# A change to a kernel

A Trainium2 kernel in raw Bass. Each change is traced through the code before it is run; then its result is given, and at the end why.

## The inputs

The reference program's inputs, by name, type and shape:

~~~text
x: float32 [16, 128, 128]
ctx_1024: float32 [16, 128, 128]
g_xattn: float32 [4]
g_ffn: float32 [4]
L0_xattn_W_proj: float32 [128, 128]
L0_xattn_b_proj: float32 [128]
L0_ffn_Wg: float32 [128, 8]
L0_ffn_W1: float32 [8, 128, 256]
L0_ffn_W2: float32 [8, 128, 256]
L0_ffn_W3: float32 [8, 256, 128]
L1_xattn_gamma_x: float32 [128]
L1_xattn_beta_x: float32 [128]
L1_xattn_gamma_l: float32 [128]
L1_xattn_beta_l: float32 [128]
L1_xattn_Wq: float32 [128, 512]
L1_xattn_Wkv: float32 [128, 1024]
L1_xattn_Wo: float32 [512, 128]
L1_ffn_router_w: float32 [16, 128]
L1_ffn_router_bias: float32 [16]
L1_ffn_up_proj: float32 [16, 128, 64]
L1_ffn_gate_proj: float32 [16, 128, 64]
L1_ffn_down_proj: float32 [16, 64, 128]
L1_ffn_sh_gate: float32 [128, 128]
L1_ffn_sh_up: float32 [128, 128]
L1_ffn_sh_down: float32 [128, 128]
L2_xattn_W_q: float32 [128, 128]
L2_xattn_b_q: float32 [128]
L2_xattn_W_k: float32 [128, 128]
L2_xattn_b_k: float32 [128]
L2_xattn_W_v: float32 [128, 128]
L2_xattn_b_v: float32 [128]
L2_xattn_W_out: float32 [128, 128]
L2_xattn_b_out: float32 [128]
L2_ffn_W_r: float32 [128, 128]
L2_ffn_W_k: float32 [128, 128]
L2_ffn_W_v: float32 [128, 128]
L2_ffn_mu_r: float32 [128]
L2_ffn_mu_k: float32 [128]
L3_xattn_Wq: float32 [128, 128]
L3_xattn_bq: float32 [128]
L3_xattn_Wk: float32 [128, 128]
L3_xattn_bk: float32 [128]
L3_xattn_Wv: float32 [128, 128]
L3_xattn_bv: float32 [128]
L3_xattn_Wo: float32 [128, 128]
L3_xattn_bo: float32 [128]
L3_ffn_Wr: float32 [8, 128]
L3_ffn_W1: float32 [8, 512, 128]
L3_ffn_b1: float32 [8, 512]
L3_ffn_W2: float32 [8, 128, 512]
L3_ffn_b2: float32 [8, 128]
~~~

## The kernel

This version passes the check below. Parts that the changes do not touch are left out, as marked.

~~~python
import concourse.bass as bass
from concourse import mybir
from contextlib import ExitStack
import numpy as np
FP32 = mybir.dt.float32
BF16 = mybir.dt.bfloat16
FP32R = mybir.dt.float32r
U32 = mybir.dt.uint32
I32 = mybir.dt.int32
ALU = mybir.AluOpType
ACT = mybir.ActivationFunctionType
AX = mybir.AxisListType
B, T, D = 16, 128, 128
EPS = 1e-5
# ... lines 15 to 26 left out
SHARE = B * T
REGIONS = (E0 + 1, E1 + 1)
LINE = D + 4
RING = 8
LINES = 6
# ... lines 32 to 47 left out
def views(tile, parts):
    at, out = 0, {}
# ... lines 50 to 58 left out
def at(tile, b):
    if isinstance(b, int):
        return tile[:, b, :]
    return tile[:, bass.ds(b, 1), :].rearrange("p o n -> p (o n)")
def wait(eng, sem, value):
    if not isinstance(value, int) or value > 0:
        eng.wait_ge(sem, value)
def wait_apart(eng, k, sem, value):
    wait(eng, sem, value)
    if not isinstance(value, int):
        eng.sem_inc(k.passed, 1)
def walk(eng, stages):
    lags = [lag for _, lag in stages]
    for t in range(min(lags), max(lags) + B):
        for stage, lag in stages:
            if 0 <= t - lag < B:
                stage(t - lag, (t - lag) % 2)
def keep_warm(nc, k, bank, columns, times=1):
    for _ in range(times):
        nc.tensor.matmul(k.bank[:, bank, 0:columns], k.c["ident"], k.consts_t[:, 0:columns], start=True, stop=True)
# ... lines 79 to 82 left out
    s.raw_stats, s.stats, s.var_eps, s.rstd = sems.new(prefix, "raw_stats stats var_eps rstd")
    return s
class Sublayer:
    def __init__(self, nc, core):
        self.nc, self.core, self.held, self.following, self.cleared = nc, core, [], [], False
    def new(self, prefix, text, following=False):
        made = [self.nc.alloc_semaphore(f"{prefix}_{name}") for name in text.split()]
        if following:
            self.following += made
        else:
            self.held += made
        return made
# ... lines 95 to 109 left out
def set_up(nc, ctx, k, a):
    def sb(name, shape, dt=FP32):
        return ctx.enter_context(nc.sbuf_tensor(name, shape, dt))
# ... lines 113 to 155 left out
    k.half = sb("half_and_eps", [128, 2])
    k.logits = sb("logits", [128, B, E1])
    k.shares = sb("expert_shares", [128, 2, B])
# ... lines 159 to 162 left out
    k.small = sb("small", [128, 256])
# ... lines 164 to 186 left out
def layer_norm_steps(nc, k, sem, st, mv, rstd, twice=False):
    def statistics(dve, src, s, n, used):
# ... lines 189 to 191 left out
        nc.vector.bn_aggr(mv[:, s, :], st[:, s, :]).then_inc(sem.stats, 1)
    def deviation(pool, s, n):
        wait(pool, sem.stats, n)
        if twice:
            nc.gpsimd.tensor_scalar(rstd[:, s, 0:1], mv[:, s, 1:2], 1.0 + EPS, EPS * EPS, ALU.mult,
                                    ALU.add).then_inc(sem.var_eps, 1)
        else:
            nc.gpsimd.tensor_tensor(rstd[:, s, 0:1], mv[:, s, 1:2], k.half[:, 1:2], ALU.add).then_inc(sem.var_eps, 1)
        wait(pool, sem.var_eps, n)
        nc.gpsimd.tensor_tensor(rstd[:, s, 1:2], rstd[:, s, 0:1], k.half[:, 0:1], ALU.pow).then_inc(sem.rstd, 1)
    def normalise(dve, dst, src, s, n):
        wait(dve, sem.rstd, n)
        return nc.vector.tensor_scalar(dst, src, mv[:, s, 0:1], rstd[:, s, 1:2], ALU.subtract, ALU.mult)
    return statistics, deviation, normalise
def routing_steps(nc, k, s, ld, n, layer):
    def choose(dve, b):
        wait(dve, s.logits_out, b + 1)
        nc.vector.max(k.top8[:, b, :], k.logits[:, b, 0:n]).then_inc(s.top, 1)
        wait(dve, s.top, b + 1)
        nc.vector.max_index(k.topi[:, b, :], k.top8[:, b, :], k.logits[:, b, 0:n]).then_inc(s.top_index, 1)
# ... lines 212 to 216 left out
    def place(dve, b, ranks):
        wait(dve, s.ranked, b + 1)
        wait(dve, s.slots, b)
        nc.vector.tensor_tensor(k.prod[:, :, 0:n], k.pick[:, b % 2, :, 0:n], over(ranks, 2, 1),
                                ALU.mult).then_inc(s.picked, 1)
        wait(dve, s.picked, b + 1)
        with nc.allow_low_precision(reason="one term of each sum is not zero, a whole number under 2**24"):
            nc.vector.tensor_reduce(k.slots[:, b, :], k.prod[:, :, 0:n], AX.X, ALU.add).then_inc(s.slots, 1)
    def rank(pe, b, ranks):
        wait(pe, s.pick, b + 1)
        wait(pe, s.marked, 2)
        wait(pe, s.counted, b)
        wait(pe, s.picked, b)
        nc.tensor.matmul(ranks, k.ones[:, 0, :], k.hist[:, 0, 0:n], start=True, stop=False)
        nc.tensor.matmul(ranks, k.ones[:, 0, :], k.hist[:, 1, 0:n], start=False, stop=False)
        nc.tensor.matmul(ranks, k.ones[:, 1, :], k.pick[:, b % 2, 0, 0:n], start=False, stop=False)
        nc.tensor.matmul(ranks, k.ones[:, 1, :], k.pick[:, b % 2, 1, 0:n], start=False, stop=True).then_inc(s.ranked, 1)
    def begin(pool):
        nc.gpsimd.iota(k.hist[:, 0, 0:n], [[SHARE // T, n]], base=0, channel_multiplier=0,
                       allow_small_or_imprecise_dtypes=True).then_inc(s.marked, 1)
        nc.gpsimd.memset(k.hist[:, 1, 0:n], 0.0).then_inc(s.marked, 1)
        if layer == 2:
            nc.gpsimd.iota(k.marks[:, :, :], [[2 * T, B], [1, 2]], base=TAGS, channel_multiplier=2,
                           allow_small_or_imprecise_dtypes=True).then_inc(s.marked, 1)
        pool.wait_ge(s.marked, 3 if layer == 2 else 2)
    def count(pool, b):
        wait(pool, s.ranked, b + 1)
        nc.gpsimd.tensor_tensor(k.hist[:, :, 0:n], k.hist[:, :, 0:n], k.pick[:, b % 2, :, 0:n],
                                ALU.add).then_inc(s.counted, 1)
    def mark(pool, b):
        wait(pool, ld.sent[b % LINES], lines_sent(layer, b))
# ... lines 248 to 256 stand in the diff
    return choose, place, rank, begin, count, mark, send
ROUTING = "top top_index pick picked slots ranked counted marked tagged"
def routing_names(sems, prefix, s):
    (s.top, s.top_index, s.pick, s.picked, s.slots, s.ranked, s.counted, s.marked, s.tagged) = sems.new(prefix, ROUTING)
def line_free(dve, s, ld, layer, b):
    wait(dve, s.xT2, b + 1 - LINES)
    wait(dve, ld.sent[b % LINES], lines_sent(layer, b))
def blocks_stored(layers, slot):
    return 16 * sum((2 * SHARE // T + n - 1 - slot + RING - 1) // RING for n in (E0, E1)[:layers])
def late_steps(nc, k, s, ld, layer):
    def fetch(pool, b):
        if b == 0:
            for slot in range(RING):
                pool.wait_ge(ld.stored[slot], blocks_stored(layer + 1, slot))
        wait(pool, s.late, b - 1)
        for j in range(2):
            nc.gpsimd.indirect_dma_start(k.late[:, b % 2, j, :], None, k.regions[layer],
                                         bass.IndirectOffsetOnAxis(k.slots[:, b, j:j + 1], 0)).then_inc(ld.late[b % 2], 16)
    def add_late(dve, b):
        wait(dve, ld.late[b % 2], 32 * (B // 2 * layer + b // 2 + 1))
        for j in range(2):
            wait(dve, s.half, b + 1) if j else None
            nc.vector.scalar_tensor_tensor(k.x[:, b, :], k.late[:, b % 2, j, 0:D], k.shares[:, j, b:b + 1], k.x[:, b, :],
                                           ALU.mult, ALU.add).then_inc(s.late if j else s.half, 1)
        wait(dve, s.late, b + 1)
    return fetch, add_late
def lines_sent(layer, b):
    return 32 * ((B - b % LINES + LINES - 1) // LINES * layer + b // LINES)
def norm_scratch(tile, at_):
    st = split(tile[:, at_:at_ + 12], 6)
    mv = split(tile[:, at_ + 12:at_ + 16], 2)
    rstd = split(tile[:, at_ + 16:at_ + 20], 2)
    return st, mv, rstd
# ... lines 290 to 375 left out
        for n, first in enumerate((0, L1D)):
# ... lines 377 to 384 left out
def small_head_attention(nc, sems, k, tag, src, masked, project, w_out, tg, tgb, w_gate, n_gate, ld, a, following=None):
# ... lines 386 to 393 left out
    MA, MB, PT = 6, 7, 4
# ... lines 395 to 403 left out
    xh2 = split(w[:, 4864:5120], D)
# ... lines 405 to 408 left out
    first = norm_scratch(k.small, 64)
# ... lines 410 to 421 left out
        s.half, s.late = sems.new(tag, "half late")
# ... lines 423 to 428 left out
    with nc.Block() as block:
        @block.sync
        def _(sp):
            sems.clear_last(sp)
            if not project:
                first_load.sync(sp)
                half = SHARE // 128 * LINE // 2
# ... lines 436 to 457 left out
        def _(pe):
            def scores(first):
                def stage(b, sl):
                    wait(pe, s.q, b + 1)
                    wait(pe, s.keys, b + 1)
                    wait(pe, s.shifted, b * 2 + (first // 2 - 1))
                    if masked and b == 0 and first == 0:
                        pe.wait_ge(s.masked, 2)
                    for g in range(first, first + 2):
                        rows_ = slice(32 * g, 32 * g + 32)
                        last = nc.tensor.matmul(bank[:, g, :], qT[rows_, sl, :],
                                                kx[rows_, sl, :, :].rearrange("p j t -> p (j t)"),
                                                start=True, stop=not masked)
                    if masked:
                        for g in range(first, first + 2):
                            for near, far in ((0, WINDOW), (WINDOW, 0)):
                                rows_ = slice(near, near + WINDOW)
                                last = nc.tensor.matmul(split(bank[rows_, g, :], T)[:, :, far:far + WINDOW],
                                                        k.maskb[rows_, near:near + WINDOW],
                                                        split(k.maskb[rows_, 128:], T)[:, :, far:far + WINDOW],
                                                        start=False, stop=True)
                    last.then_inc(s.scores, 1)
                return stage
# ... lines 481 to 490 left out
            def probs(first):
                def stage(b, sl):
                    wait(pe, s.exp, b + 1)
                    for g in range(first, first + 2):
                        wait(pe, s.pT, b * NG + (g - 1))
                        if g == 0:
                            wait(pe, s.ots, b)
                        if not project and b == 0 and g == 0:
                            pe.wait_ge(s.ctxT, 4)
                        for j in range(HG):
                            h = g * HG + j
                            last = nc.tensor.transpose(bank[:, PT + g % 2, j * T:(j + 1) * T],
                                                       k.e[:, sl, h * T:(h + 1) * T], c["ident"])
                        last.then_inc(s.ptr, 1)
                return stage
# ... lines 506 to 508 left out
            def next_T(b, sl):
# ... lines 510 to 515 left out
            def ranks(b, sl):
# ... lines 517 to 520 left out
            def in_T(b, sl):
# ... lines 522 to 526 left out
            def pv(b, sl):
                wait(pe, s.pT, b * NG + NG)
                wait(pe, s.vpad, b + 1)
                for g in range(NG):
                    for j in range(HG):
                        h = g * HG + j
                        last = nc.tensor.matmul(bank[32 * j:32 * j + 32, PT, g * T:(g + 1) * T], vpad[:, sl, h, :],
                                                k.pT[:, h * T:(h + 1) * T], start=True, stop=True)
                last.then_inc(s.pv, 1)
# ... lines 536 to 543 left out
            def busy(b, sl):
                if b < 3:
                    first_load.keep_busy(pe, 1)
            def logits(b, sl):
# ... lines 548 to 571 left out
        def _(dve):
# ... lines 573 to 581 left out
            def maximum(half):
                def stage(b, sl):
                    wait(dve, s.scores, b * 2 + (half + 1))
                    nc.vector.tensor_reduce(mx[:, sl, 8 * half:8 * half + 8],
                                            bank[:, 2 * half:2 * half + 2, :].rearrange("p g (j t) -> p (g j) t", j=HG),
                                            AX.X, ALU.max).then_inc(s.max, 1)
                return stage
            def shift(half):
                def stage(b, sl):
                    wait(dve, s.max, b * 2 + (half + 1))
                    wait(dve, s.ptr, b * NG - NG)
                    nc.vector.tensor_tensor(split(k.e[:, sl, 1024 * half:1024 * half + 1024], T),
                                            bank[:, 2 * half:2 * half + 2, :].rearrange("p g (j t) -> p (g j) t", j=HG),
                                            over(mx[:, sl, 8 * half:8 * half + 8], T, 2), ALU.subtract).then_inc(s.shifted, 1)
# ... lines 596 to 603 left out
            def add(b, sl):
# ... lines 605 to 639 left out
        def _(pool):
            def dev_in(b, sl):
                dev1(pool, sl, b + 1)
            def bias(b, sl):
# ... lines 644 to 666 left out
            def sent(b, sl):
# ... lines 668 to 682 left out
        def _(act):
# ... lines 684 to 696 left out
            def next_T(b, sl):
# ... lines 698 to 700 left out
            def in_T(b, sl):
# ... lines 702 to 718 left out
            def logits(b, sl):
# ... lines 720 to 766 left out
def latent_attention(nc, sems, k, ld, following):
# ... lines 768 to 770 left out
     s.logits, s.inv, s.max, s.nmax, s.kept, s.halved) = sems.new("a1", """
# ... lines 772 to 774 left out
    MA, MB, PT = 6, 7, 4
# ... lines 776 to 788 left out
    sc, sl2, so = (norm_names(sems, "a1_" + n) for n in ("ctx", "lat", "out"))
# ... lines 790 to 792 left out
    s.half, s.late = sems.new("a1", "half late")
# ... lines 794 to 798 left out
    SCALE = L1D ** -0.5
# ... lines 800 to 802 left out
    with nc.Block() as block:
# ... lines 804 to 808 left out
        def _(pe):
            def in_T(b, sl):
# ... lines 811 to 815 left out
            def scores(group):
                def stage(b, sl):
                    wait(pe, s.q, b + 1)
                    wait(pe, s.k_ctx, b + 1)
                    wait(pe, s.k_lat, b + 1)
                    wait(pe, s.exp, L1H * b)
                    for dims in range(2):
                        for r in range(4):
                            rows_ = slice(32 * r, 32 * r + 32)
                            last = nc.tensor.matmul(bank[:, r, group * 256:group * 256 + 256],
                                                    qT[rows_, sl, 2 * dims + group, :], kT[rows_, sl, 2 * dims + group, :],
                                                    start=dims == 0, stop=dims == 1)
                    last.then_inc(s.scores, 1)
                return stage
            def project(weight, part, done, gate):
                def stage(b, sl):
                    gate(b)
                    for p in range(L1P):
                        last = nc.tensor.matmul(bank[:, MA, p * T:(p + 1) * T], by_half[weight][:, p * 128:(p + 1) * 128],
                                                kvT[:, sl, part * T:(part + 1) * T], start=True, stop=True)
                    last.then_inc(done, 1)
                return stage
            k_ctx = project("wk1", 0, s.k1, lambda b: wait(pe, s.kvT, b + 1))
            k_lat = project("wk1", 1, s.k3, lambda b: (wait(pe, s.t1, b + 1), wait(pe, s.t2, b + 1)))
            query = project("wq1", 1, s.q1, lambda b: wait(pe, s.k_lat, b + 1))
            def values(i):
                def stage(b, sl):
                    wait(pe, s.q, b + 1) if i == 0 else wait(pe, s.v, 2 * b + 1)
                    nc.tensor.matmul(bank[:, MA, :], kvT[:, sl, i * T:(i + 1) * T], k.w["wv1"], start=True,
                                     stop=True).then_inc(s.v1, 1)
                return stage
            def probs(g0):
                def stage(b, sl):
                    for g in range(g0, g0 + 2):
                        wait(pe, s.norm, b * L1H + 2 * g + 2)
                        wait(pe, s.pT, b * 4 + (g - 1))
                        if g == 0:
                            wait(pe, s.oT, b)
                        for j in range(4):
                            n = g * 4 + j
                            last = nc.tensor.transpose(bank[:, PT + g % 2, j * T:(j + 1) * T],
                                                       k.e[:, sl, n * T:(n + 1) * T], c["ident"])
                        last.then_inc(s.ptr, 1)
                return stage
            def pv(p0):
                def stage(b, sl):
                    pv_pairs(b, sl, p0)
                return stage
            def pv_pairs(b, sl, p0):
# ... lines 865 to 874 left out
                if p0:
                    last.then_inc(s.pv, 1)
            def out(b, sl):
# ... lines 878 to 881 left out
                for p in range(L1P):
                    last = nc.tensor.matmul(bank[:, MB, 0:D], oT[:, p * 128:(p + 1) * 128],
                                            k.w["wo1"][:, p * D:(p + 1) * D], start=p == 0, stop=p == L1P - 1)
                last.then_inc(s.out, 1)
            def next_T(b, sl):
                wait(pe, s.xh2, b + 1)
# ... lines 888 to 891 left out
                nc.tensor.transpose(bank[:, MB, 128:256], k.line[:, b % LINES, 0, 0:D], c["ident"]).then_inc(s.xT2, 1)
            def logits(b, sl):
                wait(pe, s.xs2, b + 1)
                wait(pe, s.logits_out, b)
                nc.tensor.matmul(bank[:, MB, 256:256 + E1], xs2[:, sl, :], k.w["wg1"], start=True,
                                 stop=True).then_inc(s.logits, 1)
            def ranks(b, sl):
                wait(pe, s.logits_out, min(b + 2, B))
                rank(pe, b, bank[:, MB, 320:320 + E1])
            def shared_gate(q):
                def stage(b, sl):
                    if b == B - 1:
                        then.shared_gate(pe, q)
                return stage
# ... lines 906 to 918 stand in the diff
            def normalise(b, sl):
                wait(dve, s.exp, L1H * b + L1H)
                nc.vector.reciprocal(inv[:, sl, :], sums[:, sl, :]).then_inc(s.inv, 1)
                wait(dve, s.inv, b + 1)
                for h in range(L1H):
                    part = k.e[:, sl, h * 256:(h + 1) * 256]
                    nc.vector.tensor_scalar(part, part, inv[:, sl, h:h + 1], None, ALU.mult).then_inc(s.norm, 1)
            def rope_cos(b, sl):
                wait(dve, s.k1, b + 1)
                wait(dve, s.k_ctx, b)
                nc.vector.tensor_tensor(split(t1, T), split(bank[:, MA, :], T), over(c["cos"], L1P, 1),
                                        ALU.mult).then_inc(s.t1, 1)
            def rope_sin(b, sl):
                wait(dve, s.k1, b + 1)
                wait(dve, s.k_ctx, b)
                nc.vector.tensor_tensor(split(t2, T), split(bank[:, MA, :], T), over(c["sin"], L1P, 1),
                                        ALU.mult).then_inc(s.t2, 1)
            def maximum(b, sl):
                wait(dve, s.scores, 2 * b + 2)
# ... lines 938 to 942 left out
            def values(b, sl):
                wait(dve, s.v1, 2 * b + 1)
                wait(dve, s.pv, b - 2)
                nc.vector.tensor_copy(v[b % 3][:, 0, :], bank[:, MA, :]).then_inc(s.v, 1)
            def add(b, sl):
                wait(dve, s.out, b + 1)
                wait(dve, s.lh, b + 1)
                nc.vector.scalar_tensor_tensor(at(k.x, b), bank[:, MB, 0:D], tg, at(k.x, b), ALU.mult,
                                               ALU.add).then_inc(s.added, 1)
            def stats_in(b, sl):
                add_late(dve, b)
                stats_l(dve, at(k.x, b), sl, b + 1, s.lh)
                stats_c(dve, at(k.ctx, b), sl, b + 1, s.ch)
            def norm_in(b, sl):
                wait(dve, s.inT, b - 1)
                norm_l(dve, lh[:, sl, :], at(k.x, b), sl, b + 1).then_inc(s.lh, 1)
                norm_c(dve, ch[:, sl, :], at(k.ctx, b), sl, b + 1).then_inc(s.ch, 1)
            def stats_out(b, sl):
                wait(dve, s.added, b + 1)
                stats_o(dve, at(k.x, b), sl, b + 1, s.xh2)
            def norm_out(b, sl):
                line_free(dve, s, ld, 1, b)
                norm_o(dve, k.line[:, b % LINES, :, 0:D], over(k.x[:, b, :], 2, 1), sl, b + 1).then_inc(s.xh2, 1)
            def chosen(b, sl):
                choose(dve, b)
            def placed(b, sl):
                place(dve, b, bank[:, MB, 320:320 + E1])
            def logits(b, sl):
                wait(dve, s.logits, b + 1)
                nc.vector.tensor_tensor(at(k.logits, b)[:, 0:E1], bank[:, MB, 256:256 + E1], k.rows["router_bias"],
                                        ALU.add).then_inc(s.logits_out, 1)
            add_bias(dve)
            walk(dve, [(normalise, 4), (rope_sin, 2), (rope_cos, 2), (norm_out, 6), (add, 5), (maximum, 3),
# ... lines 976 to 979 left out
        def _(pool):
# ... lines 981 to 985 left out
            def rope_add(b, sl):
                wait(pool, s.t1, b + 1)
                wait(pool, s.t2, b + 1)
                wait(pool, s.scores, 2 * (b - 1))
                now, turned = split(t1, T), split(t2, T)
                nc.gpsimd.tensor_tensor(kT[:, sl, 0:2, 0:T], now[:, 0:2, :], turned[:, 2:4, :], ALU.subtract)
                nc.gpsimd.tensor_tensor(kT[:, sl, 2:4, 0:T], now[:, 2:4, :], turned[:, 0:2, :], ALU.add).then_inc(s.k_ctx, 1)
# ... lines 993 to 998 left out
            def sent(b, sl):
# ... lines 1000 to 1008 left out
        def _(act):
            def in_T(b, sl):
# ... lines 1011 to 1016 left out
            def probs(g0):
                def stage(b, sl):
                    for g in range(g0, g0 + 2):
                        wait(act, s.ptr, b * 4 + (g + 1))
                        if g == 0:
                            wait(act, s.pv, b)
                        nc.scalar.activation(k.pT[:, g * 512:(g + 1) * 512], bank[:, PT + g % 2, :],
                                             ACT.Copy).then_inc(s.pT, 1)
                return stage
            def k_lat(b, sl):
                wait(act, s.k3, b + 1)
                wait(act, s.scores, 2 * (b - 1))
                nc.scalar.activation(kT[:, sl, :, T:2 * T], split(bank[:, MA, :], T), ACT.Copy).then_inc(s.k_lat, 1)
            def query(b, sl):
                wait(act, s.q1, b + 1)
                wait(act, s.scores, 2 * (b - 1))
                nc.scalar.activation(qT[:, sl, :, :], split(bank[:, MA, :], T), ACT.Copy).then_inc(s.q, 1)
            def exps(b, sl):
# ... lines 1035 to 1037 left out
                for h in range(L1H):
                    nc.scalar.activation(k.e[:, sl, h * 256:(h + 1) * 256],
                                         bank[:, h // 2, (h % 2) * 256:(h % 2) * 256 + 256], ACT.Exp,
                                         bias=nmx[:, sl, h:h + 1], scale=SCALE,
                                         accum_out=sums[:, sl, h:h + 1]).then_inc(s.exp, 1)
            def next_T(b, sl):
                wait(act, s.xT2, b + 1)
                wait(act, s.kept, b - 1)
                wait(act, s.logits, b - 1)
                nc.scalar.activation(xs2[:, sl, :], bank[:, MB, 128:256], ACT.Copy).then_inc(s.xs2, 1)
            def outputs(b, sl):
                wait(act, s.pv, b + 1)
                wait(act, s.out, b)
                nc.scalar.activation(oT, bank[:, PT, :], ACT.Copy).then_inc(s.oT, 1)
            def values(b, sl):
                wait(act, s.v1, 2 * b + 2)
                wait(act, s.pv, b - 2)
                nc.scalar.activation(v[b % 3][:, 1, :], bank[:, MA, :], ACT.Copy).then_inc(s.v, 1)
# ... lines 1056 to 1064 left out
            walk(act, [(in_T, 0), (outputs, 3), (probs(0), 2), (k_lat, 0), (probs(2), 2), (next_T, 4), (query, 0),
                       (exps, 1), (values, 0)])
            then.scalar(act)
def expert_layer(nc, sems, k, tag, a, ld, layer, n, hidden, gated, ups, downs, gate, loaded, routed, table_bank):
    shared = layer == 1
    biased = not gated
    narrow = layer == 1
    tile = expert_tiles(k, max(hidden, 128), n, biased)
    s = Semaphores()
    (s.sums, s.steps, s.share, s.share_exp, s.xT, s.xT_out, s.up, s.hidT, s.y, s.y_out) = sems.new(tag, """
        sums steps share share_exp xT xT_out up hidT y y_out""", True)
    if gated:
        s.act, = sems.new(tag, "act", True)
    s.copied, = sems.new(tag, "copied", True)
    if shared:
        s.sg, s.su, s.sgate, s.sh, s.sy, s.sadd, s.padded = sems.new(tag, "sg su sgate sh sy sadd padded", True)
    if layer == 2:
        (s.b2, s.to, s.scaled, s.summed, s.table) = sems.new(tag, "b2 to scaled summed table", True)
        both = sems.new(tag, "both0 both1 both2 both3 both4 both5 both6 both7", True)
    got, put = ld.got, ld.put
    got_from = [blocks_stored(layer, slot) for slot in range(RING)]
    bank, nb = k.bank, tile.blocks
    linear = layer < 2
    region = k.regions[layer % 2]
    stored_from = [blocks_stored(layer, slot) for slot in range(RING)]
    chunks = max(1, hidden // 128)
    hidden_ring = 3
    wide = 2 * hidden if gated else hidden
    down_at = wide if gated else 0
    row_i, off_up, off_own = k.rows_i[0:1, :], k.offs_i[0:1, 0, :], k.offs_i[0:1, 1, :]
    up_step = wide + chunks * D if gated else hidden
# ... lines 1096 to 1102 stand in the diff
    scaled = bank[:, :, 0:2 * D].rearrange("p q (j d) -> p q j d", j=2)
    why = "the table holds row numbers and offsets bounded by the number of experts"
    def registers(kind, ap, top):
        _, values = nc.values_load_multi_w_load_instructions(ap, engines=(kind,), min_val=0, max_val=top,
                                                             skip_runtime_bounds_check_because=why)
        return values
# ... lines 1109 to 1115 left out
    def sync(sp):
# ... lines 1117 to 1119 left out
        rows_ = list(registers(mybir.EngineType.SP, row_i[:, 0:8], REGIONS[layer % 2] * SHARE - T))
        for slot in range(LINES):
            sp.wait_ge(ld.sent[slot], lines_sent(layer + 1, slot))
        def load(m):
            if m > 0 and m % 8 == 0:
                c8 = min(8, nb - m)
                rows_.extend(registers(mybir.EngineType.SP, row_i[:, m:m + c8], REGIONS[layer % 2] * SHARE - T))
# ... lines 1127 to 1136 left out
        if layer == 2:
# ... lines 1138 to 1158 left out
    def shared_gate(pe, q):
        if q == 0:
            pe.wait_ge(loaded[0], loaded[1])
        pe.wait_ge(routed.kept, 4 * q + 4)
        if q > 1:
            pe.wait_ge(s.sgate, q - 1)
        shared_in(pe, q, "sh_gate", 0, s.sg)
    def shared_up(pe, q):
# ... lines 1167 to 1256 left out
    def copy_weights(engine, kind, copy, offs, unit):
        engine.wait_ge(loaded[0], loaded[1])
        def step(m):
            if m == len(offs):
                c8 = min(8, nb - m)
                table, top = (off_up, (n - 1) * up_step) if unit == 1 else (off_own, (n - 1) * PER)
# ... lines 1263 to 1270 left out
    def scalar(act):
# ... lines 1272 to 1336 left out
        if layer < 2:
            exp_gap(act)
        else:
            act.wait_ge(s.share, SHARE_ALL)
            for q in range(B // 2):
                act.wait_ge(both[q], 16)
                for j in range(2):
                    nc.scalar.activation(scaled[:, q, j, :], tile.both[:, 2 * q + 1, j, :], ACT.Copy,
                                         scale=k.shares[:, j, 2 * q + 1:2 * q + 2]).then_inc(s.scaled, 1)
    def vector(dve):
# ... lines 1347 to 1350 left out
        v.tensor_tensor(tile.over_limit, count_at.broadcast_to([n, SHARE // T]), k.limits[0:n, :], ALU.is_gt).then_inc(s.steps, 1)
        dve.wait_ge(s.steps, OVER)
        v.tensor_reduce(tile.need, tile.over_limit, AX.X, ALU.add).then_inc(s.steps, 1)
        dve.wait_ge(s.steps, NEED)
        v.tensor_scalar(tile.coef, tile.need, -float(T), float(SHARE), ALU.mult, ALU.add).then_inc(s.steps, 1)
# ... lines 1356 to 1358 left out
        v.tensor_tensor(tile.past, k.numbers[0:n, 0, 0:nb], end_at.broadcast_to([n, nb]), ALU.is_ge).then_inc(s.steps, 1)
        dve.wait_ge(s.sums, TABLE)
        v.tensor_tensor(k.rows_i[0:1, 0:nb], line_at, k.numbers[0:1, 1, 0:nb], ALU.add).then_inc(s.steps, 1)
# ... lines 1362 to 1383 left out
        assert shared_step[0] == SHARE_GAP
        def shares():
            dve.wait_ge(s.share_exp, 1)
            share(v.tensor_scalar(den, ex, 1.0, None, ALU.add))
            share(v.reciprocal(den, den))
# ... lines 1389 to 1396 stand in the diff
        def hidden_out(m):
            dve.wait_ge(s.act, m + 1)
            if m >= hidden_ring:
                dve.wait_ge(s.y, m - hidden_ring + 1)
            if narrow:
# ... lines 1402 to 1412 left out
        def result(m):
# ... lines 1414 to 1420 left out
                v.tensor_copy(tile.y[:, m % RING, :], bank[:, 6 + m % 2, 0:D]).then_inc(s.y_out, 1)
                return
            v.tensor_tensor(tile.y[:, m % RING, :], bank[:, 6 + m % 2, 0:D], tile.b2[:, bass.ds(offs[m] * (D // PER), D)],
                            ALU.add).then_inc(s.y_out, 1)
        if layer == 2:
# ... lines 1426 to 1431 stand in the diff
            if t < nb:
                if gated:
                    hidden_out(t)
                if not linear:
                    destination(t)
            if t >= 2:
                result(t - 2)
        if layer < 2:
            shares()
        else:
            for q in range(B // 2):
                own, other = k.x[:, 2 * q, :], k.x[:, 2 * q + 1, :]
                dve.wait_ge(both[q], 16)
                for j in range(2):
                    if j:
                        dve.wait_ge(s.summed, 4 * q + 1)
                    v.scalar_tensor_tensor(own, tile.both[:, 2 * q, j, :], k.shares[:, j, 2 * q:2 * q + 1], own,
                                           ALU.mult, ALU.add).then_inc(s.summed, 1)
# ... lines 1450 to 1452 left out
                    v.tensor_tensor(other, scaled[:, q, j, :], other, ALU.add).then_inc(s.summed, 1)
    def gpsimd(pool):
        if linear:
            for slot in range(LINES):
                pool.wait_ge(ld.sent[slot], lines_sent(layer + 1, slot))
# ... lines 1458 to 1477 left out
    programs.shared_gate, programs.shared_up = shared_gate, shared_up
    return programs
def receptance_layer(nc, sems, k):
    s = Semaphores()
    (s.xh, s.xs, s.xT, s.kr, s.rk, s.ka, s.tt, s.kv, s.cleared, s.sg, s.added, s.scaled) = sems.new("f2", """
# ... lines 1483 to 1489 left out
    stats, dev, norm = layer_norm_steps(nc, k, sn, *norm_scratch(k.small, 0))
    tg = k.tg[:, 6:7]
    with nc.Block() as block:
# ... lines 1493 to 1496 left out
        def _(pe):
            def in_T(b, sl):
# ... lines 1499 to 1514 left out
            def busy(b, sl):
                if b < 4:
                    keep_warm(nc, k, 6, 256)
# ... lines 1518 to 1520 left out
        def _(act):
# ... lines 1522 to 1525 left out
            def in_T(b, sl):
# ... lines 1527 to 1548 left out
        def _(dve):
            def stats_in(b, sl):
                stats(dve, at(k.x, b), sl, b + 1, s.xh)
            def norm_in(b, sl):
                wait(dve, s.xT, b - 1)
                norm(dve, xh[:, sl, :], at(k.x, b), sl, b + 1).then_inc(s.xh, 1)
# ... lines 1555 to 1559 left out
            def add(b, sl):
                wait(dve, s.tt, b + 1)
                wait(dve, s.xh, b + 1)
                nc.vector.scalar_tensor_tensor(at(k.x, b), tt[:, sl, :], tg, at(k.x, b), ALU.mult,
                                               ALU.add).then_inc(s.added, 1)
            walk(dve, [(add, 7), (gated, 6), (stats_in, 0), (norm_in, 1)])
def correlation_block(nc, sems, k, ld, scratch_g, scratch_c):
    s = Semaphores()
    (s.xh, s.xhT, s.xT, s.qk_out, s.qkv, s.g2, s.g, s.mean, s.m, s.all_mean, s.eq,
     s.eqT, s.eqT_out, s.rank, s.exT, s.exT_out, s.cr, s.pen, s.ex, s.biased, s.sent0, s.sent1,
     s.cr2, s.sent_c, s.step, s.vm, s.vs) = sems.new("c3", """
        xh xhT xT qk_out qkv g2 g mean m all_mean eq eqT eqT_out rank exT exT_out cr pen
        ex biased sent0 sent1 cr2 sent_c step vm vs""")
    skewed = sems.new("c3", "skew0 skew1 skew2 skew3")
# ... lines 1574 to 1590 left out
    stats, dev, norm = layer_norm_steps(nc, k, sn, *norm_scratch(k.small, 0))
    with nc.Block() as block:
        @block.tensor
        def _(pe):
            def in_T(b, sl):
# ... lines 1596 to 1602 left out
            def products(b, sl):
                wait(pe, s.qk_out, b + 1)
                wait(pe, s.g2, b - 1)
                nc.tensor.matmul(bank[:, 4 + sl, 0:T], at(k.keys3, b), qT[:, sl, :], start=True, stop=True).then_inc(s.g, 1)
# ... lines 1607 to 1610 left out
            def mirror(q):
                for b in range(4 * q, 4 * q + 4):
                    last = nc.tensor.matmul(bank[:, q, (b % 4) * T:(b % 4 + 1) * T], c["mirror"], at(k.values3, b),
# ... lines 1614 to 1617 left out
                    pe.wait_ge(s.qk_out, B)
                if b >= B - 2:
                    mirror(b - (B - 2))
            def busy(b, sl):
                if b < 4:
# ... lines 1623 to 1645 stand in the diff
                wait(act, s.xT, b + 1)
                wait(act, s.qkv, b - 1)
                nc.scalar.activation(xhT[:, sl, :], bank[:, sl, 0:T], ACT.Copy).then_inc(s.xhT, 1)
            def qk(b, sl):
                wait(act, s.qkv, b + 1)
                wait(act, s.g, b - 1)
                nc.scalar.activation(qT[:, sl, :], bank[:, 2 + sl, 0:T], ACT.Identity, bias=cols["b3q"]).then_inc(s.qk_out, 1)
            walk(act, [(qk, 2), (in_T, 0)])
# ... lines 1654 to 1659 left out
            nc.scalar.activation(ex, tmp, ACT.Exp, bias=least[:, 0:1], scale=-1.0, accum_out=rs[:, 0:1]).then_inc(s.ex, 1)
# ... lines 1661 to 1665 left out
        def _(pool):
            def dev_in(b, sl):
                dev(pool, sl, b + 1)
            def bias(b, sl):
                wait(pool, s.xh, b + 1)
                nc.gpsimd.tensor_tensor(at(k.x, b), at(k.x, b), k.tgb[:, 2, :], ALU.add).then_inc(s.biased, 1)
            walk(pool, [(dev_in, 0), (bias, 2)])
        @block.sync
        def _(sp):
# ... lines 1675 to 1686 left out
            walk(sp, [(send, 0), (load, 2)])
# ... lines 1688 to 1692 left out
        def _(dve):
            def stats_in(b, sl):
                stats(dve, at(k.x, b), sl, b + 1, s.xh)
            def norm_in(b, sl):
                wait(dve, s.xT, b - 1)
                norm(dve, xh[:, sl, :], at(k.x, b), sl, b + 1).then_inc(s.xh, 1)
# ... lines 1699 to 1702 left out
            walk(dve, [(twice, 5), (stats_in, 0), (norm_in, 1)])
# ... lines 1704 to 1717 left out
            step(v.tensor_reduce(ngt[:, 0:1], gt, AX.X, ALU.add))
            dve.wait_ge(s.eqT, 1)
            v.tensor_copy(eqT, bank[:, 5, 128:128 + B]).then_inc(s.eqT_out, 1)
            step(v.tensor_scalar(ties[:, 0:1], ngt[:, 0:1], -1.0, float(TOP_SHIFTS), ALU.mult, ALU.add))
            step(v.tensor_scalar(below, gt, MASKED, -MASKED, ALU.mult, ALU.add))
# ... lines 1723 to 1725 left out
            step(v.scalar_tensor_tensor(pen, sel, MASKED, below, ALU.mult, ALU.add))
# ... lines 1727 to 1730 left out
            step(v.reciprocal(ri[:, 0:1], rs[:, 0:1]))
# ... lines 1732 to 1735 left out
def roll_block(nc, sems, k, ld, following):
    s = Semaphores()
    (s.xs2, s.agg_out, s.agg, s.added, s.out, s.xh2, s.xT2, s.logits_out, s.logits) = sems.new("r3", """
        xs2 agg_out agg added out xh2 xT2 logits_out logits""")
    c, bank, w = k.c, k.bank, k.work
    mirrored = split(k.e[:, 1, :], T)
# ... lines 1742 to 1747 stand in the diff
    st, mv, rstd = split(k.small[:, 0:24], 6), split(k.small[:, 24:32], 2), split(k.small[:, 32:40], 2)
    stats, dev, norm = layer_norm_steps(nc, k, so, st, mv, rstd)
    tg = k.tg[:, 3:4]
    with nc.Block(no_gpsimd_drain=True) as block:
        @block.sync
        def _(sp):
            sems.clear_last(sp)
            then.sync(sp)
        @block.gpsimd
# ... lines 1757 to 1771 stand in the diff
            def aggregate(b, sl):
                wait(pe, s.agg_out, b - 1)
                if b in PARTS:
                    pe.wait_ge(ld.circ[PARTS.index(b)], 16)
                nc.tensor.matmul(bank[:, sl, 0:T], mirrored[:, b, :], at(circ, b), start=True, stop=True).then_inc(s.agg, 1)
# ... lines 1777 to 1780 left out
            def next_T(b, sl):
                wait(pe, s.xh2, b + 1)
# ... lines 1783 to 1785 left out
            def ranks(b, sl):
                wait(pe, s.xs2, min(b + 2, B))
                rank(pe, b, bank[:, 5 - sl, 256:256 + E3])
            def logits(b, sl):
                wait(pe, s.xs2, b + 1)
# ... lines 1791 to 1798 stand in the diff
        def _(act):
            def aggregated(b, sl):
                wait(act, s.agg, b + 1)
                wait(act, s.out, b - 1)
                nc.scalar.activation(agg[:, sl, :], bank[:, sl, 0:T], ACT.Copy).then_inc(s.agg_out, 1)
            def next_T(b, sl):
                wait(act, s.xT2, b + 1)
# ... lines 1806 to 1819 stand in the diff
            def add(b, sl):
                wait(dve, s.out, b + 1)
                nc.vector.scalar_tensor_tensor(at(k.x, b), bank[:, 2 + sl, 0:D], tg, at(k.x, b), ALU.mult,
# ... lines 1823 to 1836 stand in the diff
                if b == B - 1:
                    return
                wait(dve, s.marked, 3)
                wait(dve, s.counted, b)
                wait(dve, s.ranked, b + 1)
                nc.vector.tensor_tensor(k.hist[:, :, 0:E3], k.hist[:, :, 0:E3], k.pick[:, sl, :, 0:E3],
                                        ALU.add).then_inc(s.counted, 1)
            def placed(b, sl):
                place(dve, b, bank[:, 5 - sl, 256:256 + E3])
            walk(dve, [(spread_out, 1), (add, 0), (placed, 4), (counted, 4), (stats_out, 0), (norm_out, 2),
                       (chosen, 3)])
            then.vector(dve)
def flamingo_layers(nc, a, out, until=8):
    ctx = ExitStack()
    with ctx:
# ... lines 1852 to 1860 left out
        ld.ctx = [ctx.enter_context(nc.semaphore(f"dma_ctx_{n}")) for n in range(4)]
# ... lines 1862 to 1865 left out
        ld.sent = [ctx.enter_context(nc.semaphore(f"dma_lines_{n}")) for n in range(LINES)]
# ... lines 1867 to 1971 left out
~~~

## The check

Each version is built for the chip and then run in the instruction-level simulator with its race detector on. The run must end, and the outputs must be finite and agree with the reference within bounds. A version can fail by a data race, a semaphore race, a deadlock, NaN or inf, wrong values, a read of memory that it has not written, or a refusal by the build. The simulator fills memory that was never written with NaN and refuses most reads of bytes that still belong to an earlier tile.

## Change 1, to the kernel above

~~~diff
--- before.py
+++ after.py
@@ -248,9 +248,6 @@
         nc.gpsimd.tensor_copy(k.line[:, b % LINES, :, D:D + 1], k.marks[:, b, :].unsqueeze(2)).then_inc(s.tagged, 1)
     def send(pool, b):
         wait(pool, s.slots, b + 1)
-        wait(pool, s.xh2, b + 1)
-        if layer == 2:
-            wait(pool, s.tagged, b + 1)
         for j in range(2):
             nc.gpsimd.indirect_dma_start(k.regions[layer % 2], bass.IndirectOffsetOnAxis(k.slots[:, b, j:j + 1], 0),
                                          k.line[:, b % LINES, j, :], None).then_inc(ld.sent[b % LINES], 16)
@@ -906,13 +903,19 @@
             def shared_up(b, sl):
                 if b == B - 1:
                     then.shared_up(pe, 0)
+            def busy(first, columns):
+                def stage(b, sl):
+                    if first <= b < 2:
+                        keep_warm(nc, k, MB, columns)
+                return stage
             products(pe)
             pe.wait_ge(ld.weights[2], 16)
             pe.wait_ge(s.halved, 4)
             done(pe)
-            walk(pe, [(scores(0), 1), (in_T, 0), (scores(1), 1), (k_ctx, 0), (out, 3), (shared_gate(0), 3),
-                      (probs(0), 2), (k_lat, 0), (probs(2), 2), (next_T, 4), (query, 0), (pv(0), 2), (values(0), 0),
-                      (logits, 4), (pv(2), 2), (values(1), 0), (ranks, 5), (shared_up, 3), (shared_gate(1), 4)])
+            walk(pe, [(scores(0), 1), (in_T, 0), (busy(0, 256), 0), (scores(1), 1), (k_ctx, 0), (busy(0, 512), 0), (out, 3),
+                      (shared_gate(0), 3), (probs(0), 2), (k_lat, 0), (busy(0, 256), 0), (probs(2), 2), (next_T, 4),
+                      (query, 0), (busy(0, 256), 0), (pv(0), 2), (values(0), 0), (busy(0, 256), 0), (logits, 4), (pv(2), 2),
+                      (values(1), 0), (ranks, 5), (shared_up, 3), (shared_gate(1), 4)])
             then.tensor(pe)
         @block.vector
         def _(dve):
@@ -1096,7 +1099,7 @@
     assert gated or chunks * D == up_step
     downs = ups if gated else downs
     PER = 4
-    FRONT = 6 if layer == 2 else 3
+    FRONT = 5 if layer == 2 else 3
     xT = k.xT[:, :, :].rearrange("p b t -> p (b t)")
     count_at, end_at = bank[0:n, table_bank, 0:1], bank[0:n, table_bank, 1:2]
     line_at, expert_at = bank[0:1, table_bank, 64:64 + nb], bank[0:1, table_bank, 128:128 + nb]
@@ -1389,8 +1392,6 @@
             share(v.tensor_scalar(k.shares[:, 0, :], den, gate, None, ALU.mult))
             share(v.tensor_tensor(k.shares[:, 1, :], ex, k.shares[:, 0, :], ALU.mult))
             assert shared_step[0] == SHARE_ALL
-        if layer == 2:
-            shares()
         offs = []
         if biased:
             dve.wait_ge(s.b2, 16)
@@ -1426,6 +1427,7 @@
             copied = copy_weights(dve, mybir.EngineType.DVE, v.tensor_copy, offs, up_step // PER)
             for m in range(COPIES - 1):
                 copied(m)
+            shares()
         for t in range(nb + 2):
             if layer == 2 and t + COPIES - 1 < nb:
                 copied(t + COPIES - 1)
@@ -1623,23 +1625,19 @@
                     keep_warm(nc, k, 7, 256)
             keep_warm(nc, k, 7, 512, 2)
             walk(pe, [(products, 3), (in_T, 0), (busy, 0), (project, 1), (means, 10), (mirrors, 6)])
-            keep_warm(nc, k, 4, 256)
             pe.wait_ge(s.m, 1)
             nc.tensor.matmul(bank[0:B, 7, 0:T], c["mean"][0:B, :], m, start=True, stop=True).then_inc(s.all_mean, 1)
-            keep_warm(nc, k, 4, 256)
             pe.wait_ge(s.eq, 1)
             nc.tensor.transpose(bank[:, 5, 128:128 + B], eq, c["ident"][0:B, 0:B]).then_inc(s.eqT, 1)
-            keep_warm(nc, k, 4, 256)
             pe.wait_ge(s.eqT_out, 1)
             nc.tensor.matmul(bank[0:B, 5, 256:256 + T], eqT, c["earlier"], start=True, stop=True).then_inc(s.rank, 1)
             mirror(2)
             pe.wait_ge(s.ex, 1)
             nc.tensor.transpose(bank[:, 6, 128:128 + B], ex, c["ident"][0:B, 0:B]).then_inc(s.exT, 1)
-            keep_warm(nc, k, 4, 256)
             pe.wait_ge(s.exT_out, 1)
             nc.tensor.matmul(bank[0:B, 6, 256:256 + T], exT, c["mirror"], start=True, stop=True).then_inc(s.cr, 1)
             mirror(3)
-            keep_warm(nc, k, 4, 512, 2)
+            keep_warm(nc, k, 4, 512)
         @block.scalar
         def _(act):
             def in_T(b, sl):
@@ -1742,6 +1740,7 @@
     circ = k.pT[:, :].rearrange("p (b t) -> p b t", b=B)
     agg, xs2 = (split(w[:, 256 * n:256 * (n + 1)], 128) for n in (1, 3))
     so = norm_names(sems, "r3_out")
+    s.root, s.table = sems.new("r3", "root table")
     routing_names(sems, "r3", s)
     choose, place, rank, begin, count, mark, send = routing_steps(nc, k, s, ld, E3, 2)
     then = following(s)
@@ -1757,15 +1756,8 @@
         def _(pool):
             def sent(b, sl):
                 send(pool, b)
-            def deviations(b, sl):
-                if b % 2 == 0:
-                    two = slice(b % 4, b % 4 + 2)
-                    wait(pool, so.var_eps, b + 2)
-                    wait(pool, s.xh2, b - 2)
-                    nc.gpsimd.tensor_tensor(rstd[:, two, 1:2], rstd[:, two, 0:1],
-                                            k.half[:, 0:1].unsqueeze(1).broadcast_to([T, 2, 1]), ALU.pow).then_inc(so.rstd, 2)
             begin(pool)
-            walk(pool, [(deviations, 0), (sent, 2)])
+            walk(pool, [(sent, 0)])
             then.gpsimd(pool)
         @block.tensor
         def _(pe):
@@ -1791,8 +1783,8 @@
                 wait(pe, s.logits_out, b)
                 nc.tensor.matmul(bank[:, 6, 0:E3], xs2[:, sl, :], k.w["wg3"], start=True, stop=True).then_inc(s.logits, 1)
             def busy(b, sl):
-                keep_warm(nc, k, 7, 256)
-            keep_warm(nc, k, 7, 512, 3)
+                keep_warm(nc, k, 7, 192)
+            keep_warm(nc, k, 7, 512, 2)
             walk(pe, [(ranks, 6), (aggregate, 1), (logits, 5), (busy, 1), (out, 1), (next_T, 4), (busy, 4)])
             then.tensor(pe)
         @block.scalar
@@ -1806,14 +1798,21 @@
                 wait(act, s.logits, b - 1)
                 nc.scalar.activation(xs2[:, sl, :], bank[:, 4 + sl, 0:T], ACT.Copy).then_inc(s.xs2, 1)
             def logits(b, sl):
-                wait_apart(act, k, s.logits, b + 1)
+                wait(act, s.tagged, b + 1)
+                wait(act, s.logits, b + 1)
                 nc.scalar.activation(at(k.logits, b)[:, 0:E3], bank[:, 6, 0:E3], ACT.Copy).then_inc(s.logits_out, 1)
+            def root(b, sl):
+                wait(act, so.stats, b + 1)
+                wait(act, so.rstd, b - 3)
+                nc.scalar.activation(rstd[:, b % 4, 0:1], mv[:, b % 4, 1:2], ACT.Sqrt,
+                                     bias=k.half[:, 1:2]).then_inc(s.root, 1)
             def marked(b, sl):
                 wait(act, s.marked, 3)
                 wait(act, ld.sent[b % LINES], lines_sent(2, b))
                 nc.scalar.activation(k.line[:, b % LINES, :, D:D + 1], k.marks[:, b, :].unsqueeze(2),
                                      ACT.Copy).then_inc(s.tagged, 1)
-            walk(act, [(logits, 5), (next_T, 4), (marked, 4), (aggregated, 0)])
+            nc.scalar.activation(k.small[:, 250:251], k.half[:, 1:2], ACT.Sqrt).then_inc(s.table, 1)
+            walk(act, [(root, 1), (logits, 5), (next_T, 4), (marked, 4), (aggregated, 0)])
             then.scalar(act)
         @block.vector
         def _(dve):
@@ -1823,14 +1822,14 @@
                                                ALU.add).then_inc(s.added, 1)
             def stats_out(b, sl):
                 wait(dve, s.added, b + 1)
-                stats(dve, at(k.x, b), b % 4, b + 1, so.var_eps)
+                stats(dve, at(k.x, b), b % 4, b + 1, s.root)
             def norm_out(b, sl):
                 line_free(dve, s, ld, 2, b)
                 norm(dve, k.line[:, b % LINES, :, 0:D], over(k.x[:, b, :], 2, 1), b % 4,
                      b + 1).then_inc(s.xh2, 1)
             def spread_out(b, sl):
-                wait(dve, so.stats, b + 1)
-                nc.vector.tensor_scalar(rstd[:, b % 4, 0:1], mv[:, b % 4, 1:2], EPS, None, ALU.add).then_inc(so.var_eps, 1)
+                wait(dve, s.root, b + 1)
+                nc.vector.reciprocal(rstd[:, b % 4, 1:2], rstd[:, b % 4, 0:1]).then_inc(so.rstd, 1)
             def chosen(b, sl):
                 choose(dve, b)
             def counted(b, sl):
~~~

### Trace

1. The diff in order.
 - `send`: drops the waits on `s.xh2` and, for layer 2, `s.tagged`. It reads `k.line` and `k.slots` and increments `ld.sent`.
 - `latent_attention`, PE: new `busy` stages write bank MB = 7, up to 512 columns, for b = 0 and 1.
 - `expert_layer`: `FRONT` for layer 2 goes from 6 to 5. `shares()` moves behind the first `COPIES - 1` copies.
 - `correlation_block`: four `keep_warm` calls on bank 4 are removed, and the last goes from two matmuls to one.
 - `roll_block`: new semaphores `root` and `table`. Pool's `deviations` stage is removed and `sent` goes to lag 0. PE warm-up is shorter.
 - `roll_block`, ACT: `logits` waits on `s.tagged`, and a new `root` (Sqrt) stage has lag 1, first in the walk. A table-warming Sqrt writes `k.small[:, 250:251]`.
 - `roll_block`, DVE: `stats_out` passes `s.root`, and `spread_out` becomes a reciprocal that increments `so.rstd`.

2. Does `send` in layer 2 still follow the write of the line? `wait(pool, s.slots, b + 1)` follows `place`, which waits for `s.ranked`. PE `ranks` waits `s.xs2 >= min(b + 2, B)`. ACT `next_T` waits `s.xT2`, and PE `next_T` waits `s.xh2 >= b + 1`. For b = 0 this gives xs2 >= 2, hence xh2 >= 1. For b = 15 it gives xs2 >= 16, hence xh2 >= 16. Those waits carry the order. The tag column follows `slots -> ranked -> pick -> top -> logits_out`, and ACT `logits` waits `s.tagged >= b + 1` before it increments `s.logits_out`. Ordered. In layer 1 `ranks` waits `s.logits_out`, which follows xs2, xT2 and xh2. Layer 0's bodies are left out.

3. `busy` in `latent_attention`: runs at t = 0 and 1. The printed uses of bank 7 start at t = 3 (`out`) and t = 4 (`next_T`, `logits`), all written by PE, which the Trainium skill (PSUM page) says starts and completes matmuls in program order. Each later user starts with its own `start=True` or a transpose, so the dummy product does not enter a result. The banks of `in_T`, `products` and `add_bias` are left out, so nothing further can be drawn.

4. `FRONT`: its uses are left out. For `shares()`, `dve.wait_ge(s.share_exp, 1)` now follows `copied(m)`. The place where ACT increments `share_exp` is left out in layer 2; no printed line makes the first copies depend on shares. ACT's final `act.wait_ge(s.share, SHARE_ALL)` still comes after them.

5. Removed warm matmuls in `correlation_block`: they had no increment and no reader in the printed lines, and the waits around them remain. Removing them takes no ordering along.

6. New operands in `roll_block`. ACT computes sqrt(var + eps) with `bias=k.half[:, 1:2]`, a [128, 1] pointer, which the engine accepts. DVE takes the reciprocal. The result is (var + eps) to the power -0.5, as before. `rstd[:, slot, 0:1]` is reused after four trips. Root(4) waits `so.rstd >= 1`, which reciprocal(0) gives; root(15) waits for 12, from reciprocal(11). The slots are guarded. `table` has no printed waiter, and no other user of column 250 is printed.

7. Can the ACT walk advance with `root` placed first? `walk` begins at the smallest lag, 0 on both ACT and DVE. ACT stages per t: root(t-1), logits(t-5), next_T(t-4), marked(t-4), aggregated(t). DVE stages per t: spread_out(t-1), add(t), placed(t-4), counted(t-4), stats_out(t), norm_out(t-2), chosen(t-3).
 - t = 0: DVE add(0), stats_out(0), making `so.stats` 1. ACT aggregated(0).
 - t = 1: ACT root(0) needs stats 1, met. DVE spread_out(0) needs root 1, met; stats_out(1) makes 2.
 - t = 2: ACT root(1) needs stats 2, met. DVE stats_out(2) makes 3, then norm_out(0).
 - t = 3: ACT root(2) needs 3, met. DVE stats_out(3) makes 4, norm_out(1), then chosen(0).
 - ACT t = 4: root(3) needs stats 4, met. next_T(0), marked(0) and aggregated(4) follow.

8. chosen(0) is `choose(dve, 0)`, whose first line is `wait(dve, s.logits_out, b + 1)`, so `logits_out >= 1`. The only increment in this block is ACT `logits`, whose b = 0 is at t = 5. Before it on the same in-order queue is root(4): `wait(act, so.stats, b + 1)` = 5. `so.stats` gets one increment per b, from `bn_aggr`. It stands at 4 after stats_out(3), and the fifth comes from stats_out(4) at DVE t = 4, behind chosen(0) at t = 3.

9. Does another increment break this loop? The block's other printed `so` increment goes to `rstd`, and Pool's `deviations` is gone. `deviation` waits for stats and never raises it. DVE executes its stream in order and cannot pass chosen(0). So DVE waits for logits_out 1, ACT waits for stats 5 before it can give it, and stats 5 sits behind the DVE wait. The counts are fixed, so timing does not matter. A middle trip has the same shape: chosen(7) at DVE t = 10 needs logits(7) at ACT t = 12, behind root(11), which needs stats_out(11) at DVE t = 11.

10. Did the old order have this loop? ACT logits(0) stood behind aggregated(4), which needs PE aggregate(4) and `s.out >= 3`. PE gets there with agg_out from aggregated(3) and earlier, and bank reuse concerns adds the DVE has already done by t = 3. No DVE stage of t = 4 was needed, and the former square-root work was on Pool, whose queue did not carry logits. The new ACT stage creates the cycle.

11. PE shows a second knot of the same kind. placed(0) at DVE t = 4 needs ranks(0), which needs xs2 >= 2, so ACT next_T(1) at t = 5, behind root(4). It comes after the first knot.

12. Weighing: the dropped waits in `send` are covered by longer chains, and the bank 7 filler shows no printed conflict. The cycle in `roll_block` between chosen(0) and root(4) occurs on every schedule and involves only printed waits. The forecast is a deadlock in the roll block, with DVE on `logits_out >= 1` and ACT on `so.stats >= 5`.

Verdict before the run: it deadlocks (chance of passing: 4 in 100).

### Result

The version deadlocked.

~~~text
DeadlockException: Deadlock detected!
simulate(): machine quiescent with 12 timeline(s) still parked — deadlock:
  Core 0: ACT waits for DVE, DVE waits for ACT.
  Core 0: ACT is stuck at I-18921 (EventSemaphore, just before kernel.py:1807): r3_out_stats (Sem208) is 4 and must be >= 5. DVE I-20581 (BNStatsAggregate, kernel.py:192) would add 1, but comes 11 instructions after I-20561, where DVE is stuck; 11 more instructions would add to it.
  Core 0: DVE is stuck at I-20561 (Max, kernel.py:209): r3_logits_out (Sem228) is 0 and must be >= 1. ACT I-18925 (Activation, kernel.py:1803) would add 1, but comes 3 instructions after I-18921, where ACT is stuck; 15 more instructions would add to it.
  Core 0: PL is stuck at I-16545 (RegisterMove, just before kernel.py:252): r3_slots (Sem217) is 0 and must be >= 1. DVE I-20573 (TensorReduce, kernel.py:224) would add 1, but comes 6
~~~

## Trying a fix

Step 8 found it: `r3_out_stats` is 4 where root(4) needs 5, and `r3_logits_out` is 0 where chosen(0) needs 1. Step 11's `next_T` knot needs the same cure. `root` must follow both stages in each trip. The message is cut after Pool's `r3_slots` wait.

~~~diff
--- before.py
+++ after.py
@@ -1813,5 +1813,5 @@
                                      ACT.Copy).then_inc(s.tagged, 1)
             nc.scalar.activation(k.small[:, 250:251], k.half[:, 1:2], ACT.Sqrt).then_inc(s.table, 1)
-            walk(act, [(root, 1), (logits, 5), (next_T, 4), (marked, 4), (aggregated, 0)])
+            walk(act, [(logits, 5), (next_T, 4), (marked, 4), (root, 1), (aggregated, 0)])
             then.scalar(act)
         @block.vector
~~~

Before logits(0) and next_T(1) at t = 5 the last root is now root(3), whose statistics DVE made before chosen(0) and placed(0). In later trips spread_out(t-1) waits behind logits(t-5) and next_T(t-4), which need only earlier DVE trips. No count changes. Left-out PE waits, the write to column 250 and expert layer 2, which the deadlock hid, remain risks; the closed cycle outweighs them. Chance of passing: 83 in 100.

The patched version passed the check.

The run confirms that moving `root` behind `logits` and `next_T` cures both knots; it was not run on a chip. No wait is removed and every other edit stays. It gives up having each root ahead of the trip's logits, transpose copy and marks. "`root` must follow both stages in each trip" is too strong: by the printed waits, lag 2 in the first position also breaks both knots, since root(3) then stands ahead of logits(0) and next_T(1) at t = 5. "Need only earlier DVE trips" rests partly on left-out PE waits.

## Why change 1 failed

The rule comes from the code: an increment must not stand behind a wait that depends on it. Before the change Pool's queue carried the power, so ACT's `logits(0)` stood behind no wait on statistics that DVE makes after chosen(0). The Trainium skill's hang-debugging page lists an unsatisfiable set of semaphore waits as a cause of hangs, and its PSUM page makes the ScalarE and VectorE queues strict FIFO. A chip would therefore hang too; not run.

The trace in hindsight. The forecast was right. Step 8 decided it, and step 9's middle trip also recounts correctly.

Step 10 rests partly on left-out lines, the waits in PE `out`, and steps 2, 3, 4 and 6 leave unseen bodies, the `FRONT` uses and column 250 open. The deadlock does not settle these doubts; the patched version keeps those edits and passed the simulator.

Step 11's second knot is real in the failing order: placed(0) precedes stats_out(4) at DVE t = 4, while next_T(1) follows root(4) at ACT t = 5. The patched version lacks it, since next_T(1) now stands ahead of root(4) and behind root(3), which needs only stats 4.

To carry over. When a stage that waits on another engine is added to a lagged in-order walk, write out both engines' stages for the trip where the older stages first meet. Check that no awaited increment stands behind a wait whose own increment, directly or through a third engine, comes only after the first engine's wait has passed.
